# A change to a kernel

A Trainium2 kernel in Tile for eight cores. Each change is traced through the code before it is run; then its result is given, and at the end why.

## The inputs

From the reference program:

~~~python
kernel_name = 'mk_macaron_d1_jaxref_r8_faab82'
_drawn_inputs = setup_float32
def setup_float32(seed: int=0):
    np.random.seed(seed)
    _w = jnp.asarray
    def _L0_attn_setup():
        import jax, jax.numpy as jnp
        import numpy as np
        B, S, D = (2, 256, 256)
        H, HD = (16, 128)
        NEG_INF = -1e+30
        def _rope_tables(seq_len, head_dim):
            freqs = 1.0 / 10000.0 ** (np.arange(0, head_dim, 2, dtype=np.float32) / head_dim)
            pos = np.arange(seq_len, dtype=np.float32)
            ang = np.outer(pos, freqs)
            return (jnp.asarray(np.cos(ang)), jnp.asarray(np.sin(ang)))
        def _apply_rope(x, cos, sin):
            x1 = x[..., 0::2]
            x2 = x[..., 1::2]
            rx1 = x1 * cos - x2 * sin
            rx2 = x1 * sin + x2 * cos
            return jnp.stack([rx1, rx2], axis=-1).reshape(x.shape)
        key = jax.random.key(0)
        ks = jax.random.split(key, 5)
        scale = 1.0 / np.sqrt(D)
        return {'x': jax.random.normal(ks[0], (B, S, D), dtype=jnp.float32), 'Wq': jax.random.normal(ks[1], (D, H * HD), dtype=jnp.float32) * scale, 'Wk': jax.random.normal(ks[2], (D, H * HD), dtype=jnp.float32) * scale, 'Wv': jax.random.normal(ks[3], (D, H * HD), dtype=jnp.float32) * scale, 'Wo': jax.random.normal(ks[4], (H * HD, D), dtype=jnp.float32) * scale}
    _L0_attn_in = _L0_attn_setup()
    def _L0_ffn_setup():
        import jax, jax.numpy as jnp
        import numpy as np
        NUM_EXPERTS = 4
        key = jax.random.key(0)
        k1, k2, k3 = jax.random.split(key, 3)
        B, N, H = (8, 256, 256)
        E = NUM_EXPERTS
        I = H * 4 // E
        x = jax.random.normal(k1, (B, N, H), dtype=jnp.float32)
        gate_up_proj = jax.random.normal(k2, (E, H, 2 * I), dtype=jnp.float32) * 0.02
        down_proj = jax.random.normal(k3, (E, I, H), dtype=jnp.float32) * 0.02
        return {'x': x, 'gate_up_proj': gate_up_proj, 'down_proj': down_proj}
    _L0_ffn_in = _L0_ffn_setup()
    _d = {'L0_attn_x': _L0_attn_in['x'], 'L0_attn_Wq': _L0_attn_in['Wq'], 'L0_attn_Wk': _L0_attn_in['Wk'], 'L0_attn_Wv': _L0_attn_in['Wv'], 'L0_attn_Wo': _L0_attn_in['Wo'], 'L0_ffn_gate_up_proj': _L0_ffn_in['gate_up_proj'], 'L0_ffn_down_proj': _L0_ffn_in['down_proj']}
    _x0 = _d['L0_attn_x']
    _d['L0_attn_x'] = jax.random.normal(jax.random.fold_in(jax.random.key(0), 1), (4, 1024, 256), dtype=_x0.dtype)
    del _x0
    return _d
def setup_float32(seed=0):
    import zlib
    import numpy as np
    out = dict(_drawn_inputs(seed))
    spreads = {}
    factors = {'L0_ffn_gate_up_proj': 3.498, 'L0_ffn_down_proj': 3.497}
    for name, (base, spread) in spreads.items():
        noise = np.random.default_rng([zlib.crc32(name.encode()), seed]).standard_normal(out[name].shape)
        drawn = base * np.exp(spread * noise) if base else spread * noise
        out[name] = jnp.asarray(drawn.astype(out[name].dtype))
    for name, factor in factors.items():
        out[name] = (out[name] * factor).astype(out[name].dtype)
    return out
def setup_inputs():
    return {k: jnp.asarray(v).astype(jnp.bfloat16) for k, v in setup_float32(0).items()}
~~~

## The kernel

This version passes the check below.

~~~python
import contextlib
import numpy as np
import ml_dtypes
import concourse.bass as bass
from concourse import mybir
from concourse.replica_groups import get_cc_xor_peer_info
BF = mybir.dt.bfloat16
F32 = mybir.dt.float32
I32 = mybir.dt.int32
AF = mybir.ActivationFunctionType
OP = mybir.AluOpType
ET = mybir.EngineType
P = 128
S = 1024
D = 256
NH = 8
SCALE = 1.0 / np.sqrt(128.0)
EPS = 1e-5
GRAM = 2.0 ** -7
LIMIT = 78.0
def input_shard_spec():
    return {}
def _tables():
    freqs = 1.0 / 10000.0 ** (np.arange(0, P, 2, dtype=np.float32) / P)
    ang = np.outer(np.arange(S, dtype=np.float32), freqs)
    cos, sin = np.cos(ang).T, np.sin(ang).T
    c = np.repeat(cos, 2, axis=0)
    s = np.repeat(sin, 2, axis=0)
    s[0::2] *= -1.0
    return np.concatenate([c, s], axis=1).astype(ml_dtypes.bfloat16)
def _recompute(tc, ins, out, tab_d, id_d):
    nc = tc.nc
    x, wq, wk, wv, wo = (ins["L0_attn_" + n] for n in ("x", "Wq", "Wk", "Wv", "Wo"))
    gup, dnp = ins["L0_ffn_gate_up_proj"], ins["L0_ffn_down_proj"]
    with (
        tc.tile_pool(name="fc", bufs=1) as fc,
        tc.tile_pool(name="fw", bufs=2) as fw,
        tc.tile_pool(name="fs", bufs=2, space=bass.MemoryType.PSUM) as fs,
        tc.tile_pool(name="fm", bufs=2, space=bass.MemoryType.PSUM) as fm,
        tc.tile_pool(name="ft", bufs=2, space=bass.MemoryType.PSUM) as ft,
    ):
        def wide(shape):
            return fs.tile(shape, F32, name="fs", tag="fs")
        def mid(shape):
            return fm.tile(shape, F32, name="fm", tag="fm")
        ident = fc.tile([P, P], BF, name="f_ident")
        nc.gpsimd.dma_start(out=ident[:], in_=id_d[:, :])
        tab = fc.tile([P, 2, S], BF, name="f_tab")
        nc.gpsimd.dma_start(out=tab[:], in_=tab_d[:, :].rearrange("p (c s) -> p c s", c=2))
        gu = fc.tile([P, 4, 2, 512], BF, name="f_gu")
        dn = fc.tile([P, 4, 2, D], BF, name="f_dn")
        for e in range(4):
            nc.gpsimd.dma_start(out=gu[:, e], in_=gup[e, :, :].rearrange("(k p) f -> p k f", p=P))
            nc.gpsimd.dma_start(out=dn[:, e], in_=dnp[e, :, :].rearrange("(k p) f -> p k f", p=P))
        nhalf = fc.tile([P, 1], F32, name="f_nhalf")
        nc.gpsimd.memset(nhalf[:], -0.5)
        xs = fc.tile([P, 8, D], BF, name="f_xs")
        x1 = fc.tile([P, 8, D], F32, name="f_x1")
        ys = fc.tile([P, 8, D], BF, name="f_ys")
        h2T = fc.tile([P, 2, S], BF, name="f_h2T")
        qT = fc.tile([P, S], BF, name="f_qT")
        kT = fc.tile([P, S], BF, name="f_kT")
        v_sb = fc.tile([P, 8, P], BF, name="f_v")
        ctxT = fc.tile([P, S], BF, name="f_ctxT")
        mask = fc.tile([P, 8, S], BF, name="f_mask")
        nc.gpsimd.memset(mask[:], 0.0)
        for i in range(8):
            nc.gpsimd.affine_select(out=mask[:, i, :], in_=mask[:, i, :], pattern=[[-1, S]], compare_op=OP.is_ge, fill=-1e30, base=i * P, channel_multiplier=1)
        def norm_flip(src):
            st = fw.tile([P, 6], F32, name="f_st")
            mv = fw.tile([P, 2], F32, name="f_mv")
            nc.vector.bn_stats(out=st[:], in_=src)
            nc.vector.bn_aggr(out=mv[:], in_=st[:])
            rs = fw.tile([P, 1], F32, name="f_rs")
            nc.vector.tensor_scalar(out=rs[:], in0=mv[:, 1:2], scalar1=EPS, scalar2=None, op0=OP.add)
            nc.gpsimd.tensor_tensor(out=rs[:], in0=rs[:], in1=nhalf[:], op=OP.pow)
            h = fw.tile([P, D], BF, name="f_h")
            nc.vector.tensor_scalar(out=h[:], in0=src, scalar1=mv[:, 0:1], scalar2=rs[:], op0=OP.subtract, op1=OP.mult)
            ps = ft.tile([P, 2, P], BF, name="ft", tag="ft")
            for k in range(2):
                nc.tensor.transpose(out=ps[:, k, :], in_=h[:, k * P:(k + 1) * P], identity=ident[:])
            return ps
        def at(t, i):
            return t[:, bass.ds(i, 1), :].rearrange("p a d -> p (a d)")
        def ffn(src, dst):
            with tc.For_i(0, 4) as e:
                hT = fw.tile([P, 2, 256], BF, name="f_hT")
                for f in range(2):
                    nc.scalar.copy(out=hT[:, :, f * P:(f + 1) * P], in_=norm_flip(at(src, 2 * e + f))[:])
                g_ps = wide([P, 4, 256])
                for c in range(4):
                    for k in range(2):
                        nc.tensor.matmul(g_ps[:, c, :], lhsT=at(gu[:, :, k, c * P:(c + 1) * P], e), rhs=hT[:, k, :], start=(k == 0), stop=(k == 1))
                th = fw.tile([P, 2, 256], F32, name="f_th")
                nc.scalar.activation(th[:], g_ps[:, 0:2], AF.Tanh, scale=0.5)
                nc.vector.scalar_tensor_tensor(out=th[:], in0=th[:], scalar=1.0, in1=g_ps[:, 0:2], op0=OP.add, op1=OP.mult)
                it = fw.tile([P, 2, 256], BF, name="f_it")
                nc.vector.tensor_tensor(out=it[:], in0=g_ps[:, 2:4], in1=th[:], op=OP.mult)
                for f in range(2):
                    d_ps = mid([P, D])
                    for c in range(2):
                        nc.tensor.matmul(d_ps[:], lhsT=it[:, c, f * P:(f + 1) * P], rhs=at(dn[:, :, c, :], e), start=(c == 0), stop=(c == 1))
                    nc.vector.scalar_tensor_tensor(out=at(dst, 2 * e + f), in0=d_ps[:], scalar=0.25, in1=at(src, 2 * e + f), op0=OP.mult, op1=OP.add)
        with tc.For_i(0, 4) as b:
            xv = x[bass.ds(b, 1), :, :].rearrange("b (f p e) d -> e p (b f) d", f=2, e=4)
            ov = out[bass.ds(b, 1), :, :].rearrange("b (f p e) d -> e p (b f) d", f=2, e=4)
            for e in range(4):
                nc.gpsimd.dma_start(out=xs[:, 2 * e:2 * e + 2, :], in_=xv[e])
            ffn(xs, x1)
            hv = h2T[:].rearrange("p k (f q e) -> p k e f q", f=2, e=4)
            with tc.For_i(0, 4) as e:
                for f in range(2):
                    nc.vector.tensor_copy(out=hv[:, :, bass.ds(e, 1), f, :].rearrange("p k e q -> p k (e q)"), in_=norm_flip(at(x1, 2 * e + f))[:])
            with tc.For_i(0, 2048, P) as c0:
                wh = fw.tile([P, 3, 2, P], BF, name="f_wh")
                for n, w in enumerate((wq, wk, wv)):
                    nc.gpsimd.dma_start(out=wh[:, n], in_=w[:, bass.ds(c0, P)].rearrange("(k p) f -> p k f", p=P))
                woh = fw.tile([P, D], BF, name="f_woh")
                nc.gpsimd.dma_start(out=woh[:], in_=wo[bass.ds(c0, P), :])
                for n, dst in enumerate((qT, kT)):
                    qb = fw.tile([P, S], BF, name="f_qb")
                    for t in range(2):
                        ps = mid([P, 512])
                        for k in range(2):
                            nc.tensor.matmul(ps[:], lhsT=wh[:, n, k, :], rhs=h2T[:, k, t * 512:(t + 1) * 512], start=(k == 0), stop=(k == 1))
                        nc.scalar.copy(out=qb[:, t * 512:(t + 1) * 512], in_=ps[:])
                    qs = fw.tile([P, S], BF, name="f_qs")
                    a = qb[:].rearrange("(i two) f -> i two f", two=2)
                    s = qs[:].rearrange("(i two) f -> i two f", two=2)
                    nc.gpsimd.dma_start(out=s[:, 0], in_=a[:, 1])
                    nc.gpsimd.dma_start(out=s[:, 1], in_=a[:, 0])
                    nc.vector.tensor_tensor(out=qb[:], in0=qb[:], in1=tab[:, 0, :], op=OP.mult)
                    nc.vector.tensor_tensor(out=qs[:], in0=qs[:], in1=tab[:, 1, :], op=OP.mult)
                    nc.vector.tensor_tensor(out=dst[:], in0=qb[:], in1=qs[:], op=OP.add)
                for j in range(8):
                    ps = mid([P, P])
                    for k in range(2):
                        nc.tensor.matmul(ps[:], lhsT=h2T[:, k, j * P:(j + 1) * P], rhs=wh[:, 2, k, :], start=(k == 0), stop=(k == 1))
                    nc.scalar.copy(out=v_sb[:, j, :], in_=ps[:])
                with tc.For_i(0, 8) as i:
                    ps = wide([P, S])
                    for a in range(0, S, 512):
                        nc.tensor.matmul(ps[:, a:a + 512], lhsT=qT[:, bass.ds(i * P, P)], rhs=kT[:, a:a + 512], start=True, stop=True)
                    sc = fw.tile([P, S], F32, name="f_sc")
                    nc.vector.scalar_tensor_tensor(out=sc[:], in0=ps[:], scalar=float(SCALE), in1=at(mask, i), op0=OP.mult, op1=OP.add)
                    m = fw.tile([P, 1], F32, name="f_m")
                    nc.vector.reduce_max(out=m[:], in_=sc[:], axis=mybir.AxisListType.X)
                    nc.vector.tensor_scalar(out=m[:], in0=m[:], scalar1=-1.0, scalar2=None, op0=OP.mult)
                    pe = fw.tile([P, S], BF, name="f_pe")
                    l = fw.tile([P, 1], F32, name="f_l")
                    nc.scalar.activation(pe[:], sc[:], AF.Exp, bias=m[:], accum_out=l[:])
                    nc.vector.reciprocal(out=l[:], in_=l[:])
                    pT = fw.tile([P, 8, P], BF, name="f_pT")
                    for j in range(8):
                        tp = ft.tile([P, P], BF, name="ft", tag="ft")
                        nc.tensor.transpose(out=tp[:], in_=pe[:, j * P:(j + 1) * P], identity=ident[:])
                        nc.vector.tensor_copy(out=pT[:, j, :], in_=tp[:])
                    cps = mid([P, P])
                    for j in range(8):
                        nc.tensor.matmul(cps[:], lhsT=pT[:, j, :], rhs=v_sb[:, j, :], start=(j == 0), stop=(j == 7))
                    cx = fw.tile([P, P], BF, name="f_cx")
                    nc.vector.tensor_scalar(out=cx[:], in0=cps[:], scalar1=l[:], scalar2=None, op0=OP.mult)
                    tp = ft.tile([P, P], BF, name="ft", tag="ft")
                    nc.tensor.transpose(out=tp[:], in_=cx[:], identity=ident[:])
                    nc.scalar.copy(out=ctxT[:, bass.ds(i * P, P)], in_=tp[:])
                cv = ctxT[:].rearrange("p (f q e) -> p e f q", f=2, e=4)
                for e in range(4):
                    for f in range(2):
                        ps = mid([P, D])
                        nc.tensor.matmul(ps[:], lhsT=cv[:, e, f, :], rhs=woh[:], start=True, stop=True)
                        nc.vector.tensor_tensor(out=x1[:, 2 * e + f, :], in0=x1[:, 2 * e + f, :], in1=ps[:], op=OP.add)
            ffn(x1, ys)
            for e in range(4):
                nc.gpsimd.dma_start(out=ov[e], in_=ys[:, 2 * e:2 * e + 2, :])
def kernel(tc, ins, outs):
    nc = tc.nc
    out = outs[0]
    tab_d = nc.inline_tensor(_tables(), name="rope_tab")
    id_d = nc.inline_tensor(np.eye(P).astype(ml_dtypes.bfloat16), name="ident_tab")
    with tc.tile_pool(name="outer", bufs=1) as op_:
        flag = op_.tile([1, 1], I32, name="flag")
        _fast(tc, ins, out, tab_d, id_d, flag)
        bad = nc.values_load(flag[0:1, 0:1], min_val=0, max_val=1 << 17, skip_runtime_bounds_check_because="only compared with zero")
        with tc.If(bad > 0, preferred_fallthrough_block=False):
            _recompute(tc, ins, out, tab_d, id_d)
def _fast(tc, ins, out, tab_d, id_d, flag):
    nc = tc.nc
    x, wq, wk, wv, wo = (ins["L0_attn_" + n] for n in ("x", "Wq", "Wk", "Wv", "Wo"))
    gup, dnp = ins["L0_ffn_gate_up_proj"], ins["L0_ffn_down_proj"]
    with (
        tc.tile_pool(name="const", bufs=1) as cp,
        tc.tile_pool(name="work", bufs=2) as wp,
        tc.tile_pool(name="ptp", bufs=3) as ptp,
        tc.tile_pool(name="sps", bufs=2, space=bass.MemoryType.PSUM) as sp_,
        tc.tile_pool(name="mps", bufs=2, space=bass.MemoryType.PSUM) as mp_,
        tc.tile_pool(name="small", bufs=2, space=bass.MemoryType.PSUM) as smallp,
    ):
        def s_ps(shape, dtype=F32):
            return sp_.tile(shape, dtype, name="s", tag="s")
        def m_ps(shape, dtype=F32):
            return mp_.tile(shape, dtype, name="m", tag="m")
        def small(shape, dtype=F32):
            return smallp.tile(shape, dtype, name="small", tag="small")
        pid = nc.sync.partition_id()
        bidx = pid // 2
        par = pid % 2
        x_sb = cp.tile([P, 4, D], BF, name="x_sb")
        xb = x[bass.ds(bidx, 1), :, :].rearrange("b (k q e r) d -> e r q (b k) d", k=4, e=2, r=2)
        def xload(k0, k1):
            for e in range(2):
                nc.sync.dma_start(out=x_sb[e * 64:(e + 1) * 64, k0:k1, :], in_=xb[e, bass.ds(par, 1), :, k0:k1, :].rearrange("r q k d -> (r q) k d"))
        apid = nc.scalar.partition_id()
        apar = nc.scalar.snap(apid % 2)
        nc.scalar.dma_start(
            out=x_sb[64:128, 0:1, :],
            in_=x[bass.ds(apid // 2, 1), :, :].rearrange("b (k q e r) d -> e r q (b k) d", k=4, e=2, r=2)[1, bass.ds(apar, 1), :, 0:1, :].rearrange("r q k d -> (r q) k d"),
        )
        nc.sync.dma_start(out=x_sb[0:64, 0:1, :], in_=xb[0, bass.ds(par, 1), :, 0:1, :].rearrange("r q k d -> (r q) k d"))
        xload(1, 4)
        ident = cp.tile([P, P], BF, name="ident")
        nc.scalar.dma_start(out=ident[:], in_=id_d[:, :])
        gu2 = cp.tile([P, 2, 2, 512], BF, name="gu2")
        for e in range(2):
            nc.sync.dma_start(out=gu2[:, e], in_=gup[bass.ds(par + 2 * e, 1), :, :].rearrange("e (k p) f -> p (e k) f", p=P))
        dn2 = cp.tile([P, 2, 2, D], BF, name="dn2")
        for e in range(2):
            nc.sync.dma_start(out=dn2[:, e], in_=dnp[bass.ds(par + 2 * e, 1), :, :].rearrange("e (k p) f -> p (e k) f", p=P))
        wg = cp.tile([P, 2, 2, 256], BF, name="wg")
        for i, w in enumerate((wq, wk)):
            nc.sync.dma_start(out=wg[:, i], in_=w[:, bass.ds(pid * 256, 256)].rearrange("(k p) f -> p k f", p=P))
        wq_sb = cp.tile([P, 2, 1024], BF, name="wq_sb")
        wk_sb = cp.tile([P, 2, 1024], BF, name="wk_sb")
        wv_sb = cp.tile([P, 2, 1024], BF, name="wv_sb")
        for w_sb, w in ((wv_sb, wv), (wq_sb, wq), (wk_sb, wk)):
            nc.sync.dma_start(out=w_sb[:], in_=w[:, bass.ds(par * 1024, 1024)].rearrange("(k p) f -> p k f", p=P))
        tab = cp.tile([P, 2, S], BF, name="tab")
        nc.sync.dma_start(out=tab[:], in_=tab_d[:, :].rearrange("p (c s) -> p c s", c=2))
        wo_sb = cp.tile([P, NH, D], BF, name="wo_sb")
        vpar = nc.vector.partition_id() % 2
        v_own = nc.vector.snap(vpar)
        v_peer = nc.vector.snap(1 - vpar)
        early = cp.tile([P, 2], F32, name="early")
        nc.vector.memset(early[:, bass.ds(v_own, 1)], 0.0)
        nc.vector.memset(early[:, bass.ds(v_peer, 1)], 0.0)
        nhalf = cp.tile([P, 4], F32, name="nhalf")
        nc.gpsimd.memset(nhalf[:], -0.5)
        zero = cp.tile([P, 512], BF, name="zero")
        nc.vector.memset(zero[:], 0.0)
        warm = cp.tile([P, 4], F32, name="warm")
        nc.scalar.activation(warm[:], nhalf[:], AF.Silu)
        x1 = cp.tile([P, 4, D], F32, name="x1")
        hx = cp.tile([P, 4, D], BF, name="hx")
        hr = cp.tile([P, 4, D], BF, name="hr")
        h2T = [cp.tile([P, 2, 256], BF, name="h2T%d" % b) for b in range(4)]
        qT = cp.tile([P, NH, S], BF, name="qT")
        kT = cp.tile([P, NH, S], BF, name="kT")
        v_sb = cp.tile([P, 8, NH, 130], BF, name="v_sb")
        nc.gpsimd.memset(v_sb[:, :, :, 128:129], 1.0)
        ctxT = cp.tile([P, NH, S], BF, name="ctxT")
        rl = cp.tile([P, NH, 8], F32, name="rl")
        rbuf = cp.tile([P, 4, D], BF, name="rbuf")
        wsb = cp.tile([P, 4, D], BF, name="wsb")
        ybuf = cp.tile([P, 4, D], BF, name="ybuf")
        gbuf = cp.tile([P, 4, 8, D], BF, name="gbuf")
        nc.vector.memset(flag[:], 0)
        ones = cp.tile([P, P], BF, name="ones")
        peak = cp.tile([P, 8, 4], F32, name="peak")
        fscale = cp.tile([P, 1], F32, name="fscale")
        safe = cp.tile([P, 1], F32, name="safe")
        root32 = cp.tile([P, 4], F32, name="root32")
        nc.gpsimd.memset(root32[:], 1.0 / 32)
        tabg = cp.tile([P, 2, S], BF, name="tabg")
        nc.gpsimd.memset(ones[:], 1.0)
        def stats(src, n):
            st = wp.tile([P, n, 6], F32, name="st", tag="st%d" % n, bufs=4)
            mv = wp.tile([P, n, 2], F32, name="mv", tag="mv%d" % n, bufs=4)
            for k in range(n):
                nc.vector.bn_stats(out=st[:, k, :], in_=src[:, k, :])
            for k in range(n):
                nc.vector.bn_aggr(out=mv[:, k, :], in_=st[:, k, :])
            return mv
        def rstd(mv, n):
            rs = wp.tile([P, n], F32, name="rs", tag="rs%d" % n, bufs=4)
            nc.vector.tensor_scalar(out=rs[:], in0=mv[:, :, 1], scalar1=EPS, scalar2=None, op0=OP.add)
            nc.gpsimd.tensor_tensor(out=rs[:], in0=rs[:], in1=nhalf[:, :n], op=OP.pow)
            return [(mv[:, k, 0:1], rs[:, k:k + 1]) for k in range(n)]
        def apply(dst, src, ms, eng=nc.vector):
            eng.tensor_scalar(out=dst, in0=src, scalar1=ms[0], scalar2=ms[1], op0=OP.subtract, op1=OP.mult)
        def popcount(v):
            return bin(v).count("1")
        def peer(arm, xor):
            return get_cc_xor_peer_info(arm.logical, xor, node_id_4=arm.node_id_4)
        def send(cc, sem, arm, xor, dst, src):
            pi = peer(arm, xor)
            cc.remote_dma(dst, src, remote_sem=cc.sems[sem], pid=pi.peer_pid, routing_id=pi.peer_routing_id, dma_engine_mask=pi.peer_dma_mask)
        def swap(cc, sem, dst, src):
            for arm in tc.SwitchCoreId([ET.Pool], n=128):
                send(cc, sem, arm, 1, dst, src)
                cc.wait_inc(cc.sems[sem], popcount(peer(arm, 1).peer_dma_mask), acquire=[dst])
        def flip_in(h):
            ps = small([P, 2, P], BF)
            for k in range(2):
                nc.tensor.transpose(out=ps[:, k, :], in_=h[:, k * P:(k + 1) * P], identity=ident[:])
            return ps
        def ffn_up(hT):
            gu_ps = m_ps([P, 4, 2, 64])
            for c in range(4):
                for e in range(2):
                    for k in range(2):
                        nc.tensor.matmul(gu_ps[:, c, e, :], lhsT=gu2[:, e, k, c * P:(c + 1) * P], rhs=hT[:, k, e * 64:(e + 1) * 64], start=(k == 0), stop=(k == 1))
            return gu_ps
        def ffn_down(d_ps, it):
            for e in range(2):
                for c in range(2):
                    nc.tensor.matmul(d_ps[e * 64:(e + 1) * 64, :], lhsT=it[:, c, e, :], rhs=dn2[:, e, c, :], start=(c == 0), stop=(c == 1))
        def front(b, cc):
            src, dst = x_sb[:, b, :], x1[:, b, :]
            v = {}
            def ln_stats(o):
                v["st"] = wp.tile([P, 6], F32, name="st", tag="st", bufs=8)
                v["mv"] = wp.tile([P, 2], F32, name="mv", tag="mv", bufs=8)
                nc.vector.bn_stats(out=v["st"][:], in_=o)
                nc.vector.bn_aggr(out=v["mv"][:], in_=v["st"][:])
            def ln_eps():
                v["rs"] = wp.tile([P, 1], F32, name="rs", tag="rs", bufs=8)
                nc.vector.tensor_scalar(out=v["rs"][:], in0=v["mv"][:, 1:2], scalar1=EPS, scalar2=None, op0=OP.add)
            def ln_pow():
                nc.gpsimd.tensor_tensor(out=v["rs"][:], in0=v["rs"][:], in1=nhalf[:, :1], op=OP.pow)
            def ln_apply(o, eng=nc.vector):
                v["h"] = wp.tile([P, D], BF, name="h", tag="h", bufs=6)
                apply(v["h"][:], o, (v["mv"][:, 0:1], v["rs"][:]), eng)
            def t_flip():
                v["ps"] = flip_in(v["h"])
            def t_c():
                v["hT"] = wp.tile([P, 2, P], BF, name="hT", tag="hT", bufs=4)
                nc.scalar.copy(out=v["hT"][:], in_=v["ps"][:])
            def t_d():
                v["gu"] = ffn_up(v["hT"])
            def t_e():
                v["th"] = wp.tile([P, 2, 2, 64], F32, name="th1", tag="th1", bufs=4)
                nc.scalar.activation(v["th"][:], v["gu"][:, 0:2], AF.Silu)
            def t_f():
                v["it"] = wp.tile([P, 2, 2, 64], BF, name="it1", tag="it1", bufs=4)
                nc.vector.tensor_tensor(out=v["it"][:], in0=v["gu"][:, 2:4], in1=v["th"][:], op=OP.mult)
            def t_g():
                v["d"] = s_ps([P, D])
                ffn_down(v["d"], v["it"])
            def t_h():
                nc.vector.scalar_tensor_tensor(out=dst, in0=v["d"][:], scalar=0.5, in1=src, op0=OP.mult, op1=OP.add)
            def t_i():
                ln_stats(dst)
                ln_eps()
            def t_o():
                nc.scalar.copy(out=hx[:, b], in_=v["ps"][:].rearrange("p k q -> p (k q)"))
            def t_p():
                swap(cc, b, hr[:, b], hx[:, b])
            to = h2T[b][:].rearrange("p k (q e r) -> p r k e q", r=2, e=2)
            def t_q():
                nc.scalar.copy(out=to[:, bass.ds(apar, 1)].rearrange("p r k e q -> p (r k) e q"), in_=hx[:, b].rearrange("p (k e q) -> p k e q", k=2, e=2))
            def t_r():
                nc.vector.tensor_copy(out=to[:, bass.ds(v_peer, 1)].rearrange("p r k e q -> p (r k) e q"), in_=hr[:, b].rearrange("p (k e q) -> p k e q", k=2, e=2))
            return dict(
                S=lambda: (ln_stats(src), ln_eps()), R=ln_eps, P=ln_pow, a=lambda: ln_apply(src, nc.vector), b=t_flip, c=t_c, d=t_d, e=t_e, f=t_f, g=t_g,
                h=t_h, i=t_i, l=ln_pow, m=lambda: ln_apply(dst), n=t_flip, o=t_o, p=t_p, q=t_q, r=t_r,
            )
        def score_bound(cc):
            v = {}
            def gram(i):
                if i == 0:
                    v["g"] = small([P, 4, P])
                for h in range(2):
                    for k in range(2):
                        w = wg[:, i, k, h * P:(h + 1) * P]
                        nc.tensor.matmul(v["g"][:, 2 * i + h, :], lhsT=w, rhs=w, start=(k == 0), stop=(k == 1))
            def evac(n):
                v["a"] = wp.tile([P, 4, P], BF, name="gram", tag="gram", bufs=2)
                if n == 0:
                    nc.scalar.mul(out=v["a"][:], in_=v["g"][:], mul=GRAM)
                else:
                    nc.scalar.copy(out=v["a"][:], in_=v["g"][:])
            def square():
                v["g"] = small([P, 4, P])
                for n in range(4):
                    nc.tensor.matmul(v["g"][:, n, :], lhsT=v["a"][:, n, :], rhs=v["a"][:, n, :], start=True, stop=True)
            def square_elems():
                v["sq"] = wp.tile([P, 4, P], BF, name="gramsq", bufs=1)
                nc.scalar.activation(v["sq"][:], v["g"][:], AF.Square)
            def col_sums():
                v["c"] = small([P, 4])
                for n in range(4):
                    nc.tensor.matmul(v["c"][:, n:n + 1], lhsT=v["sq"][:, n, :], rhs=ones[:, 0:1], start=True, stop=True)
            def z0():
                v["cb"] = wp.tile([P, 4], BF, name="colsum", bufs=1)
                nc.vector.tensor_copy(out=v["cb"][:], in_=v["c"][:])
            def z1():
                v["t"] = small([P, 4])
                nc.tensor.matmul(v["t"][:], lhsT=ones[:], rhs=v["cb"][:], start=True, stop=True)
            def z2():
                v["r"] = wp.tile([P, 4], F32, name="root", bufs=1)
                nc.vector.tensor_scalar(out=v["r"][:], in0=v["t"][:], scalar1=2.0 ** -120, scalar2=None, op0=OP.max)
            def z3():
                nc.gpsimd.tensor_tensor(out=v["r"][:], in0=v["r"][:], in1=root32[:], op=OP.pow)
            def b0():
                cc.remote_dma_broadcast_einops(peak[:], v["r"][:], remote_sem=cc.sems[12], repeat="R p f -> S p R f")
            def c0():
                cc.wait_inc(cc.sems[12], 16, acquire=[peak[:]])
            def z4():
                mx = wp.tile([P, 2], F32, name="peakmax", bufs=1)
                nc.vector.tensor_reduce(out=mx[:], in_=peak[:].rearrange("p r (i h) -> p i r h", i=2), op=OP.max, axis=mybir.AxisListType.XY)
                nc.vector.tensor_tensor(out=safe[:], in0=mx[:, 0:1], in1=mx[:, 1:2], op=OP.mult)
                nc.vector.reciprocal(out=safe[:], in_=safe[:])
                nc.vector.tensor_scalar(out=safe[:], in0=safe[:], scalar1=float(LIMIT * GRAM / (1.04 * D * SCALE)), scalar2=1.0, op0=OP.mult, op1=OP.min)
                nc.vector.tensor_scalar(out=flag[:], in0=safe[0:1, :], scalar1=1.0, scalar2=None, op0=OP.is_lt)
                nc.vector.tensor_scalar(out=fscale[:], in0=safe[:], scalar1=float(SCALE), scalar2=None, op0=OP.mult)
            def t0():
                nc.vector.tensor_scalar(out=tabg[:], in0=tab[:], scalar1=safe[:], scalar2=None, op0=OP.mult)
            return dict(
                G0=lambda: gram(0), G1=lambda: gram(1), E0=lambda: evac(0), E1=lambda: evac(1), E2=lambda: evac(2), H0=square, H1=square, H2=square,
                U0=square_elems, Y0=col_sums, Z0=z0, Z1=z1, Z2=z2, Z3=z3, Z4=z4, B0=b0, C0=c0, T0=t0,
            )
        def proj_mm(h, t, i, qb, ev=True):
            w_sb = (wq_sb, wk_sb)[i]
            ps = m_ps([P, 512])
            for c in range(2):
                for k in range(2):
                    nc.tensor.matmul(ps[:, c * 256:(c + 1) * 256], lhsT=w_sb[:, k, h * P:(h + 1) * P], rhs=h2T[2 * t + c][:, k, :], start=(k == 0), stop=(k == 1))
            if ev:
                nc.scalar.copy(out=qb[:, i], in_=ps[:])
            return ps
        def qb_tile():
            return wp.tile([P, 2, 512], BF, name="qb", tag="qb", bufs=4)
        def rope_a(qb, t):
            qs = rope_swap(qb)
            return qs, rope_cos(qb, t)
        def rope_swap(qb):
            qs = wp.tile([P, 2, 512], BF, name="qs", tag="qs", bufs=4)
            a = qb[:].rearrange("(i two) c f -> i two c f", two=2)
            s = qs[:].rearrange("(i two) c f -> i two c f", two=2)
            nc.sync.dma_start(out=s[:, 0], in_=a[:, 1])
            nc.sync.dma_start(out=s[:, 1], in_=a[:, 0])
            return qs
        def rope_cos(qb, t, tab=tabg):
            cos = tab[:, 0:1, t * 512:(t + 1) * 512].broadcast_to([P, 2, 512])
            qc = wp.tile([P, 2, 512], BF, name="qc", tag="qc", bufs=3)
            nc.gpsimd.tensor_tensor(out=qc[:], in0=qb[:], in1=cos, op=OP.mult)
            return qc
        def rope_b(h, t, qs, qc, tab=tabg):
            sin = tab[:, 1:2, t * 512:(t + 1) * 512].broadcast_to([P, 2, 512])
            nc.vector.tensor_tensor(out=qs[:], in0=qs[:], in1=sin, op=OP.mult)
            for i, dst in enumerate((qT, kT)):
                nc.vector.tensor_tensor(out=dst[:, h, t * 512:(t + 1) * 512], in0=qc[:, i], in1=qs[:, i], op=OP.add)
        def proj_v(i, c, ev=True):
            ps = m_ps([P, 512])
            for k in range(2):
                nc.tensor.matmul(ps[:], lhsT=h2T[i // 2][:, k, (i % 2) * P:(i % 2 + 1) * P], rhs=wv_sb[:, k, c * 512:(c + 1) * 512], start=(k == 0), stop=(k == 1))
            if ev:
                v_evac(i, c, ps)
            return ps
        def v_evac(i, c, ps):
            eng = nc.scalar.copy if c else nc.vector.tensor_copy
            eng(out=v_sb[:, i, c * 4:c * 4 + 4, 0:128], in_=ps[:].rearrange("p (h d) -> p h d", d=P))
        mark = {}
        order = "A0 A1 A2 B0 A3 C0 A4 B1 A5 C1 A6 A7 B2 B3 C2 B4 B5 B6 B7 C3 C4 C5 C6 C7".split()
        items = [(int(o[1]), "AB".index(o[0])) for o in order if o[0] in "AB"]
        def raw(u):
            return (u.h, u.q0 // 512) in items[:4]
        class Unit:
            def __init__(self, h, q0, nt):
                self.h, self.q0, self.nt, self.t0 = h, q0, nt, q0 // P
                kt = list(range(self.t0 + nt))
                w = {j: min(nt, self.t0 + nt - j) * P for j in kt}
                groups, cur, tot = [], [], 0
                for j in kt:
                    if tot + w[j] > 1024:
                        groups.append(cur)
                        cur, tot = [], 0
                    cur.append(j)
                    tot += w[j]
                groups.append(cur)
                self.w, self.groups = w, groups[::-1]
                self.total = sum(w.values())
                self.off, self.col, self.pv, self.cx = 0, {}, None, None
            def start(self):
                self.pt = ptp.tile([P, 1920 + 128], BF, name="pt", tag="pt")
            def scores(self, g):
                h, pt, qe = self.h, self.pt, self.q0 + self.nt * P
                ps = s_ps([P, 1024])
                o, off = 0, self.off
                for j in self.groups[g]:
                    w = self.w[j]
                    mark["pe"] = nc.tensor.matmul(ps[:, o:o + w], lhsT=kT[:, h, j * P:(j + 1) * P], rhs=qT[:, h, qe - w:qe], start=True, stop=True).ins
                    self.col[j] = off + o + w - self.nt * P
                    o += w
                nc.scalar.activation(pt[:, off:off + o], ps[:, 0:o], AF.Exp, bias=-6.0, scale=fscale[:] if raw(self) else float(SCALE))
                dg = [j for j in self.groups[g] if j >= self.t0]
                for a in range(0, len(dg), 2):
                    j = dg[a]
                    step = self.w[j]
                    c0 = self.col[j] + (j - self.t0) * P
                    v = pt[:, c0:c0 + 2 * step].rearrange("p (a b) -> p a b", b=step)[:, :, 0:P]
                    nc.gpsimd.affine_select(out=v, in_=v, pattern=[[0, 2], [1, P]], compare_op=OP.is_ge, fill=0.0, base=0, channel_multiplier=-1)
                self.off += o
            def context(self, i):
                h = self.h
                i2, ii = divmod(i, 2)
                if i == 0:
                    self.cx = wp.tile([P, 4, P], BF, name="cx", tag="cx", bufs=3)
                if ii == 0:
                    self.pv = small([P, 2, 130])
                pv = self.pv
                js = list(range(self.t0 + i + 1))
                for n, j in enumerate(js):
                    c0 = self.col[j] + i * P
                    nc.tensor.matmul(pv[:, ii, 0:129], lhsT=self.pt[:, c0:c0 + P], rhs=v_sb[:, j, h, 0:129], start=(n == 0), stop=(n == len(js) - 1))
                if ii:
                    a = self.t0 + i2 * 2
                    r = rl[:, h, a:a + 2]
                    nc.vector.reciprocal(out=r, in_=pv[:, :, 128])
                    mark["dve"] = nc.vector.tensor_tensor(out=self.cx[:, i2 * 2:i2 * 2 + 2, :], in0=pv[:, :, 0:128], in1=r.unsqueeze(2).broadcast_to([P, 2, P]), op=OP.mult).ins
            def flip(self):
                tp = small([P, 4, P], BF)
                for i in range(self.nt):
                    nc.tensor.transpose(out=tp[:, i, :], in_=self.cx[:, i, :], identity=ident[:])
                nb = self.nt // 2
                nc.vector.tensor_copy(
                    out=ctxT[:, self.h, self.q0:self.q0 + self.nt * P].rearrange("p (b r e q) -> p b e r q", b=nb, r=2, e=2),
                    in_=tp[:, 0:self.nt].rearrange("p a f -> p (a f)").rearrange("p (b q e r) -> p b e r q", b=nb, r=2, e=2),
                )
        part = {}
        def wo_mm(b, h0, h1):
            po = m_ps([P, 2, D])
            for r in range(2):
                for h in range(h0, h1):
                    nc.tensor.matmul(po[:, r, :], lhsT=ctxT[:, h, b * 256 + r * P:b * 256 + (r + 1) * P], rhs=wo_sb[:, h, :], start=(h == h0), stop=(h == h1 - 1))
            own = po[:, bass.ds(v_own, 1), :].rearrange("p r d -> p (r d)")
            oth = po[:, bass.ds(v_peer, 1), :].rearrange("p r d -> p (r d)")
            if h1 < NH:
                po_o = wp.tile([P, D], F32, name="part_o", tag="part_o", bufs=1)
                po_p = wp.tile([P, D], F32, name="part_p", tag="part_p", bufs=1)
                nc.vector.tensor_copy(out=po_p[:], in_=oth)
                nc.vector.tensor_tensor(out=po_o[:], in0=own, in1=x1[:, b], op=OP.add)
                part[b] = (po_o, po_p)
                return
            ow = wp.tile([P, D], F32, name="ow", tag="ow", bufs=2)
            if b in part:
                po_o, po_p = part[b]
                nc.vector.tensor_tensor(out=wsb[:, b], in0=oth, in1=po_p[:], op=OP.add)
                nc.vector.tensor_tensor(out=ow[:], in0=own, in1=po_o[:], op=OP.add)
            else:
                nc.vector.tensor_copy(out=wsb[:, b], in_=oth)
                nc.vector.tensor_tensor(out=ow[:], in0=own, in1=x1[:, b], op=OP.add)
            part[b] = ow
        def post(b, cc):
            ow = part[b]
            swap(cc, 4 + b, rbuf[:, b], wsb[:, b])
            yield
            yield
            x2 = wp.tile([P, D], F32, name="x2", tag="x2", bufs=2)
            nc.vector.tensor_tensor(out=x2[:], in0=ow[:], in1=rbuf[:, b], op=OP.add)
            h3 = wp.tile([P, D], BF, name="h3", tag="h3", bufs=2)
            (ms,) = rstd(stats(x2[:].unsqueeze(1), 1), 1)
            yield
            if b < 2:
                yield
            apply(h3[:], x2[:], ms)
            yield
            ps = flip_in(h3)
            hT = wp.tile([P, 2, P], BF, name="hT3", tag="hT3", bufs=2)
            nc.scalar.copy(out=hT[:], in_=ps[:])
            yield
            gu_ps = ffn_up(hT)
            th = wp.tile([P, 2, 2, 64], F32, name="th", tag="th", bufs=2)
            nc.scalar.activation(th[:], gu_ps[:, 0:2], AF.Tanh, scale=0.5)
            nc.vector.scalar_tensor_tensor(out=th[:], in0=th[:], scalar=1.0, in1=gu_ps[:, 0:2], op0=OP.add, op1=OP.mult)
            it = wp.tile([P, 2, 2, 64], BF, name="it", tag="it", bufs=2)
            nc.vector.tensor_tensor(out=it[:], in0=gu_ps[:, 2:4], in1=th[:], op=OP.mult)
            yield
            d_ps = m_ps([P, D])
            ffn_down(d_ps, it)
            nc.vector.scalar_tensor_tensor(out=ybuf[:, b], in0=d_ps[:], scalar=0.25, in1=x2[:], op0=OP.mult, op1=OP.add)
            yield
            for arm in tc.SwitchCoreId([ET.Pool, ET.SP] + [ET.Activation] * (b == 3), n=128):
                me = arm.logical % 8
                send(cc, 8 + b, arm, me, gbuf[:, b, me, :], ybuf[:, b])
                if me == 0:
                    n = sum(popcount(get_cc_xor_peer_info(arm.logical ^ m, m, node_id_4=arm.node_id_4).peer_dma_mask) for m in range(8))
                    cc.wait_inc(cc.sems[8 + b], n, acquire=[gbuf[:, b]])
                    for e in range(2):
                        (nc.scalar if e and b == 3 else nc.sync).dma_start(
                            out=out[:, b * 256:(b + 1) * 256, :].rearrange("b (q e r) d -> e q b (r d)", e=2, r=2)[e],
                            in_=gbuf[e * 64:(e + 1) * 64, b].rearrange("q (b r) d -> q b (r d)", r=2),
                        )
            yield
        with tc.collective(replica_groups=[list(range(8))], shared_outs=[hr[:], rbuf[:], gbuf[:], peak[:]], sems=13) as cc:
            spec = dict(A=(0, 4), B=(512, 2), C=(768, 2))
            units = [Unit(int(o[1]), *spec[o[0]]) for o in order]
            use = [n for n, o in enumerate(order) if o[0] in "AB"]
            last = {k: max(n for n, o in enumerate(order) if o[0] == k) for k in "ABC"}
            pend = []
            state = dict(nproj=0)
            def project():
                n = state["nproj"]
                state["nproj"] += 1
                if n >= len(items):
                    return
                h, t = items[n]
                qb = qb_tile()
                yield
                for i in range(2):
                    proj_mm(h, t, i, qb)
                    yield
                pend.append((h, t, *rope_a(qb, t)))
            def rope_fin():
                if pend:
                    rope_b(*pend.pop(0))
            def run(g):
                for _ in g:
                    pass
            def v_tile(i):
                for c in range(2):
                    proj_v(i, c)
            seq = (
                "S0 P0 S1 a0 P1 S3 z z z z z b0 c0 a1 P3 S2 z z z z z d0 a3 b1 P2 e0 z b3 c1 f0 c3 z z z d1 a2 g0 e1 d3 f1 G0 h0 e3 b2 G1 i0 c2 g1 E0 f3 d2 l0 h1 H0 i1 "
                "e2 g3 E1 m0 l1 f2 z z n0 h3 H1 o0 m1 z g2 E2 i3 p0 n1 q0 h2 z H2 o1 l3 i2 q1 U0 p1 m3 r0 z z z z z z Y0 l2 n3 V01 Z0 o3 m2 q3 Z1 V00 p3 r1 W01 Z2 n2 "
                "W00 Z3 z J00 o2 q2 p2 z J01 K00 r3 B0 z J11 K01 z J10 D0 r2 M0 K11 z J21 K10 z J20 D1 K21 C0 z J30 K20 M1 Z4 J31 D2 K30 N0 V40 K31 D3 V41 W40 M2 N1 "
                "W41 V50 V51 W50 M3 W51 N2 V60 V61 W60 W61 N3 V70 V71 W70 W71 T0 V31 V30 W31 W30 V20 V21 W20 W21 V10 V11 W10 W11 "
            ).split()
            fr = [front(b, cc) for b in range(4)]
            bound = score_bound(cc)
            hold = {}
            def task(n):
                k, i = n[0], int(n[1]) if len(n) > 1 else 0
                if k == "z":
                    spin(1, 256)
                elif k == "V":
                    hold[n[1:]] = proj_v(i, int(n[2]), False)
                elif k == "W":
                    v_evac(i, int(n[2]), hold[n[1:]])
                elif k == "J":
                    hold["J" + n[1:]] = proj_mm(*items[i], int(n[2]), None, False)
                elif k == "K":
                    if "qb%d" % i not in hold:
                        hold["qb%d" % i] = qb_tile()
                    nc.scalar.copy(out=hold["qb%d" % i][:, int(n[2])], in_=hold["J" + n[1:]][:])
                elif k == "D":
                    hold["qs%d" % i] = rope_swap(hold["qb%d" % i])
                elif k == "M":
                    hold["qc%d" % i] = rope_cos(hold["qb%d" % i], items[i][1], tab if i < 4 else tabg)
                elif k == "N":
                    rope_b(*items[i], hold["qs%d" % i], hold["qc%d" % i], tab if i < 4 else tabg)
                elif k in "GEHUYZBCT":
                    bound[n]()
                else:
                    fr[i][k]()
            with tc.manual_schedule(engines={ET.PE, ET.Activation, ET.DVE, ET.Pool}):
                idle = s_ps([P, 1024])
                def spin(n, w):
                    for _ in range(n):
                        nc.tensor.matmul(idle[:, 0:w], lhsT=zero[:, 0:P], rhs=zero[:, 0:w], start=True, stop=True)
                spin(14, 512)
                for n in seq:
                    task(n)
            state["nproj"] = 4
            LEAD = 5
            vq = []
            posts = []
            def tick():
                with contextlib.ExitStack() as es:
                    for i in mark.values():
                        es.enter_context(tc.issue_after(i))
                    for p in list(posts):
                        try:
                            next(p)
                        except StopIteration:
                            posts.remove(p)
            prev = pprev = None
            for n, u in enumerate(units):
                if n == 4:
                    nc.sync.dma_start(out=wo_sb[:], in_=wo[bass.ds(par * 1024, 1024), :].rearrange("(h p) f -> p h f", p=P))
                pj = project() if state["nproj"] < len(use) and use[state["nproj"]] <= n + LEAD else iter(())
                next(pj, None)
                u.start()
                nctx = prev.nt if prev else 0
                per = max(1, nctx // 2)
                for g in range(2):
                    u.scores(g)
                    if g == 0 and pprev:
                        pprev.flip()
                    for i in range(g * per, min(nctx, (g + 1) * per)):
                        prev.context(i)
                        if i == g * per and g == 0:
                            rope_fin()
                    if g == 0 and not prev:
                        rope_fin()
                    next(pj, None)
                    if n >= 1 and vq:
                        proj_v(*vq.pop(0))
                    tick()
                next(pj, None)
                pprev, prev = prev, u
                if n == last['A'] + 2:
                    for b in range(2):
                        wo_mm(b, 0, NH)
                        posts.append(post(b, cc))
                if n == last['B'] + 2:
                    wo_mm(2, 0, NH)
                    posts.append(post(2, cc))
                if n == 23:
                    wo_mm(3, 0, 6)
            pprev.flip()
            for g in range(2):
                prev.context(g)
            prev.flip()
            while posts:
                tick()
            wo_mm(3, 6, NH)
            last = post(3, cc)
            next(last)
            idle2 = s_ps([P, 512])
            for _ in range(12):
                nc.tensor.matmul(idle2[:], lhsT=zero[:, 0:P], rhs=zero[:], start=True, stop=True)
            for _ in last:
                pass
~~~

## The check

Each version is built for the chip and then run in the instruction-level simulator with its race detector on. The run must end, and the outputs must be finite and agree with the reference within bounds. A version can fail by a data race, a semaphore race, a deadlock, NaN or inf, wrong values, a read of memory that it has not written, or a refusal by the build. The simulator fills memory that was never written with NaN and refuses most reads of bytes that still belong to an earlier tile. Tile gives a tile its slot at its first write; tiles of one tag take their slots in the order in which the code first writes them, while other ready work may be reordered; a deadlock over slots is found when the kernel is built. The race detector takes semaphore waits and drains, with what follows from them, as order. Queue order serves between TensorE's matmuls and transposes, except in the row-tile case below; on another engine it does not order a compute instruction's write after an earlier compute instruction's read, whatever the distance. It also counts as data races, when nothing orders them, two engines on one PSUM bank and 32-partition quadrant, reads included; two matmuls from different row tiles of one tiling mode into one bank and quadrant; and two Pool instructions in which different Q7 cores both read or both write the same 16 partitions, the cores being counted from each operand's start partition. A wait on an engine's compute instruction covers its earlier compute instructions. Most reads of SBUF or PSUM bytes last written under another tensor's name are refused, padding included.

## Change 1, to the kernel above

~~~diff
--- before.py
+++ after.py
@@ -463,7 +463,7 @@
         order = "A0 A1 A2 B0 A3 C0 A4 B1 A5 C1 A6 A7 B2 B3 C2 B4 B5 B6 B7 C3 C4 C5 C6 C7".split()
         items = [(int(o[1]), "AB".index(o[0])) for o in order if o[0] in "AB"]
         def raw(u):
-            return (u.h, u.q0 // 512) in items[:4]
+            return (u.h, u.q0 // 512) in items[:1]
         class Unit:
             def __init__(self, h, q0, nt):
                 self.h, self.q0, self.nt, self.t0 = h, q0, nt, q0 // P
@@ -622,8 +622,8 @@
             seq = (
                 "S0 P0 S1 a0 P1 S3 z z z z z b0 c0 a1 P3 S2 z z z z z d0 a3 b1 P2 e0 z b3 c1 f0 c3 z z z d1 a2 g0 e1 d3 f1 G0 h0 e3 b2 G1 i0 c2 g1 E0 f3 d2 l0 h1 H0 i1 "
                 "e2 g3 E1 m0 l1 f2 z z n0 h3 H1 o0 m1 z g2 E2 i3 p0 n1 q0 h2 z H2 o1 l3 i2 q1 U0 p1 m3 r0 z z z z z z Y0 l2 n3 V01 Z0 o3 m2 q3 Z1 V00 p3 r1 W01 Z2 n2 "
-                "W00 Z3 z J00 o2 q2 p2 z J01 K00 r3 B0 z J11 K01 z J10 D0 r2 M0 K11 z J21 K10 z J20 D1 K21 C0 z J30 K20 M1 Z4 J31 D2 K30 N0 V40 K31 D3 V41 W40 M2 N1 "
-                "W41 V50 V51 W50 M3 W51 N2 V60 V61 W60 W61 N3 V70 V71 W70 W71 T0 V31 V30 W31 W30 V20 V21 W20 W21 V10 V11 W10 W11 "
+                "W00 Z3 z J00 o2 q2 p2 z J01 K00 r3 B0 z J11 K01 z J10 D0 r2 M0 K11 z J21 K10 z J20 D1 K21 C0 z J30 K20 M1 Z4 T0 J31 D2 K30 N0 V40 K31 D3 V41 W40 M2 N1 "
+                "W41 V50 V51 W50 M3 W51 N2 V60 V61 W60 W61 N3 V70 V71 W70 W71 V31 V30 W31 W30 V20 V21 W20 W21 V10 V11 W10 W11 "
             ).split()
             fr = [front(b, cc) for b in range(4)]
             bound = score_bound(cc)
@@ -645,9 +645,9 @@
                 elif k == "D":
                     hold["qs%d" % i] = rope_swap(hold["qb%d" % i])
                 elif k == "M":
-                    hold["qc%d" % i] = rope_cos(hold["qb%d" % i], items[i][1], tab if i < 4 else tabg)
+                    hold["qc%d" % i] = rope_cos(hold["qb%d" % i], items[i][1], tab if i < 1 else tabg)
                 elif k == "N":
-                    rope_b(*items[i], hold["qs%d" % i], hold["qc%d" % i], tab if i < 4 else tabg)
+                    rope_b(*items[i], hold["qs%d" % i], hold["qc%d" % i], tab if i < 1 else tabg)
                 elif k in "GEHUYZBCT":
                     bound[n]()
                 else:
~~~

### Trace

1. The diff, hunk by hunk.
 - `raw(u)`: `items[:4]` becomes `items[:1]`; it selects the Exp scale, `fscale[:]` or `float(SCALE)`.
 - `seq`: `T0` moves from after `W71` to directly after `Z4`, ahead of `J31 D2 K30 N0`. T0 writes `tabg` on VectorE, reading `tab` and `safe`.
 - `task`, M and N: `tab if i < 4` becomes `tab if i < 1`; items 1 to 3 read `tabg` in `rope_cos` (Pool) and `rope_b` (VectorE).

2. What are the items? `order` filtered to A and B gives A0 A1 A2 B0 A3 B1 ..., so `items` = (0,0),(1,0),(2,0),(0,1),(3,0),... Item 0 is head 0, t=0; item 3 is head 0, t=1.

3. Which M and N run before T0 in the new sequence? The order is `D0 r2 M0 K11 ... D1 K21 C0 z J30 K20 M1 Z4 T0 J31 D2 K30 N0`. M0 uses `tab`, which is proper for i=0. M1 stands before Z4 and T0, and with i=1 it now calls `rope_cos(hold["qb1"], 0, tabg)`. The Pool multiply `nc.gpsimd.tensor_tensor(out=qc[:], in0=qb[:], in1=cos, op=OP.mult)` thus reads `tabg[:, 0:1, 0:512]` ahead, in program order, of the only write, `nc.vector.tensor_scalar(out=tabg[:], ...)` in t0.

4. Does anything else write `tabg` earlier? `tabg = cp.tile([P, 2, S], BF, name="tabg")` is followed by `nc.gpsimd.memset(ones[:], 1.0)`, which concerns `ones`; the memset before it concerns `root32`. No other line names `tabg` as an output. The pool `const` has bufs=1 and the tile its own name, so no earlier tile passes bytes to it.

5. Could Tile order the read after the write? Dependencies come from access history in traced order: a RAW edge needs an earlier write. At M1 the history of `tabg` is empty, so T0 becomes a WAR successor of M1. Besides, `tc.manual_schedule(engines={ET.PE, ET.Activation, ET.DVE, ET.Pool})` covers both Pool and DVE, and the code order is M1 then Z4 then T0. Pool's own queue also puts C0's `wait_inc` before M1, but C0 writes `peak`, not `tabg`.

6. Is M1 truly reached with i=1? `k, i = n[0], int(n[1])` gives k="M", i=1; `hold["qb1"]` was set by K11 (J11, then K11; K10 later), all before M1. `tab if 1 < 1 else tabg` yields `tabg`. The read is unconditional, on all eight cores.

7. How would it surface? A tile takes its slot at its first write; M1 reads `tabg` with no write yet made. The tile has no slot at the time of the read, or its bytes have never been written and hold NaN. Either way the first wrong event is a read of unwritten memory. If it survived as NaN, `qc` for head 1 would carry NaN into `qT`/`kT`; that is later than the read itself.

8. The remaining places. M2 stands after T0 and M3 after it too; N1, N2 and N3 likewise, so their `tabg` reads follow the write. N0 uses `tab`. T0 is issued after Z4, which writes `safe`, and both are on VectorE with Tile's own dependency between them. `tab` comes from a sync DMA; T0's read follows it by a RAW edge.

9. Is the scaling consistent otherwise? A head's A unit has `self.q0 // 512` = 0, so `raw` is true only for (0,0). Item 0's q and k are unscaled and use `fscale`, which carries `safe*SCALE`. For B0 (head 0, q0=512), q is scaled by `safe` but its k tiles 0 to 3 come from item 0, with no scale, and k tiles 4 to 7 come from item 3, now scaled. tabg multiplies both q and k, so for items from 4 on the product carries safe squared. With `safe` = min(...,1) equal to 1 nothing differs; below 1 `flag` is set and `_recompute` overwrites the output. So the values agree either way, and this suspicion yields no fault.

10. Does C0's position or a semaphore change? `B0`, `C0` and `cc.sems[12]` stay in place; T0 adds no increment or wait of its own in the code. No operand shape or dtype changes, and no tile is added, so space is as before.

11. Weighing: the certain fault is M1's read of `tabg` before T0, met on every core and every schedule, since program order itself sets the read first. Any NaN is only its consequence. The forecast is a read of memory never written, caught at M1's multiply or while the slot of `tabg` is resolved.

Verdict before the run: it reads memory that it has not written, or goes out of bounds (chance of passing: 3 in 100).

### Result

The version read memory that it had not written, or went out of bounds.

~~~text
concourse.bass_interp.WorkerFailure: Worker process crashed during simulation: 1 (exit code 1), 2 (exit code 1), 3 (exit code 1), 4 (exit code 1), 6 (exit code 1), 7 (exit code 1), 8 (exit code 1)
Worker 1 raised RuntimeError: Attempt to read data for sbuf tensor tabg_180 (id: 42) accessed memory that's uninitialized
(The other workers' errors are in this exception's `raised`, and on stderr.)
~~~

## Trying a fix

Step 3 found it: worker 1's message names `tabg_180` (id 42), the tile that M1 reads before T0 writes it. The repair must put that write ahead of M1; moving M1 behind `T0` keeps items 1 to 3 on `tabg`, whereas a threshold of 2 would drop item 1.

~~~diff
--- before.py
+++ after.py
@@ -623,5 +623,5 @@
                 "S0 P0 S1 a0 P1 S3 z z z z z b0 c0 a1 P3 S2 z z z z z d0 a3 b1 P2 e0 z b3 c1 f0 c3 z z z d1 a2 g0 e1 d3 f1 G0 h0 e3 b2 G1 i0 c2 g1 E0 f3 d2 l0 h1 H0 i1 "
                 "e2 g3 E1 m0 l1 f2 z z n0 h3 H1 o0 m1 z g2 E2 i3 p0 n1 q0 h2 z H2 o1 l3 i2 q1 U0 p1 m3 r0 z z z z z z Y0 l2 n3 V01 Z0 o3 m2 q3 Z1 V00 p3 r1 W01 Z2 n2 "
-                "W00 Z3 z J00 o2 q2 p2 z J01 K00 r3 B0 z J11 K01 z J10 D0 r2 M0 K11 z J21 K10 z J20 D1 K21 C0 z J30 K20 M1 Z4 T0 J31 D2 K30 N0 V40 K31 D3 V41 W40 M2 N1 "
+                "W00 Z3 z J00 o2 q2 p2 z J01 K00 r3 B0 z J11 K01 z J10 D0 r2 M0 K11 z J21 K10 z J20 D1 K21 C0 z J30 K20 Z4 T0 M1 J31 D2 K30 N0 V40 K31 D3 V41 W40 M2 N1 "
                 "W41 V50 V51 W50 M3 W51 N2 V60 V61 W60 W61 N3 V70 V71 W70 W71 V31 V30 W31 W30 V20 V21 W20 W21 V10 V11 W10 W11 "
             ).split()
~~~

With `Z4 T0 M1`, every `tabg` read follows its write, and Tile adds the cross-engine wait. The new risk is that Pool waits in M1 for VectorE, which waits for `peak`; B0 and all `swap` sends stand earlier, so no cycle forms. The `qc` tiles are still first written as M0, M1, M2, M3 in three slots, and M3 follows N0. Values stay equal where `safe` is 1. No second fault appears. Chance of passing: 93 in 100.

The patched version passed the check.

The run confirms that the reorder removes the failure in the simulator; the patched version was not run on a chip. The patch cures the fault and keeps the whole change except `M1`'s place. It gives up `M1`'s chance to run before `Z4` and `T0`. Another place would be anywhere between `T0` and `N1`. "all `swap` sends stand earlier" holds only for `p0` to `p3`; those in `post` come later.

## Why change 1 failed

The rule is the check's: a version can fail by a read of memory that it has not written. At `M1` there is no earlier write to depend on, so Tile can only make `T0` wait for the read.

In the first kernel `M1` stood at the same place and was safe because `tab if i < 4` gave it `tab`, loaded by DMA.

A chip would be harmed by the code's own order: Pool would multiply by whatever bytes lay there, so head 1's first-half rotated q and k would be wrong. Not run on a chip.

The trace in hindsight. The forecast was right, and step 3 decided it with the right pair.

Step 2 is false where it lists "A0 A1 A2 B0 A3 B1": A4 comes before B1 in `order`; its listed items are right.

Step 5 is false in "Pool's own queue also puts C0's `wait_inc` before M1": `cc.wait_inc` by default executes nothing and holds no engine; later accesses of `peak`, such as Z4's, wait.

Step 9 says too little in "for items from 4 on": after this change `tabg` reaches both q and k from item 1 on. It is false in "k tiles 4 to 7": with `B=(512, 2)` the unit B0 has `kt` from 0 to 5, so it takes only tiles 4 and 5 from item 3; tiles 6 and 7 are used by C0.

The result settles step 7's doubt: `tabg` was a placed tensor, its bytes unwritten, found in simulation. For step 11's "every core", seven of the workers are listed, 5 not among them.

To carry over. When a change switches an operand to a table computed later in a hand-ordered task list, look up each switched task's position against the task that writes the table, not only the consumers after the moved write.
